# Normalized attention, shared gated MLP and routed top-2 experts with residual

A Trainium2 kernel in raw Bass, and a series of changes to it. Each change is traced through the code, then its result is given.

The kernel loads 4096 tokens into `X` in eight groups, normalizes them and forms attention scores, gate logits and a shared MLP on the tensor, vector and scalar engines. Routing picks two experts per token, and `gpsimd` scatters the token rows into `xslot`, 80 tiles of 128 rows sorted by expert. All engines but `sync` then run `steps`, a software pipeline over those tiles: at step `j` the stages for tiles `j + 1`, `j`, `j - 1`, `j - 2` and `j - 3` run, with two `PS` banks for each stage but the last and eight slots in `RX`, `meta` and `yb`. Nine loop turns of `UN` = 8 steps stand between fixed steps, in which `has` drops tiles outside 0 to 79. Counting semaphores such as `r_tp`, `r_y`, `d_rx` and `d_y` order the stages, and a closing loop adds the two expert rows per token to `X` and stores the sum.

## The inputs

The reference program's inputs, by name, type and shape:

~~~text
L0_attn_x: float32 [16, 256, 128]
L0_attn_Wq: float32 [8, 8]
L0_attn_Wk: float32 [8, 8]
L0_attn_Wv: float32 [8, 8]
L0_ffn_gate_w: float32 [128, 16]
L0_ffn_gate_b: float32 [16]
L0_ffn_w1: float32 [16, 128, 176]
L0_ffn_b1: float32 [16, 176]
L0_ffn_w3: float32 [16, 128, 176]
L0_ffn_b3: float32 [16, 176]
L0_ffn_w2: float32 [16, 176, 128]
L0_ffn_b2: float32 [16, 128]
L0_ffn_sw1: float32 [128, 352]
L0_ffn_sb1: float32 [352]
L0_ffn_sw3: float32 [128, 352]
L0_ffn_sb3: float32 [352]
L0_ffn_sw2: float32 [352, 128]
L0_ffn_sb2: float32 [128]
~~~

## The kernel

This version passes the check below.

~~~python
import concourse.bass as bass
from concourse import mybir
from contextlib import ExitStack
ALU = mybir.AluOpType
ACT = mybir.ActivationFunctionType
AX = mybir.AxisListType
F32 = mybir.dt.float32
BF16 = mybir.dt.bfloat16
I32 = mybir.dt.int32
U32 = mybir.dt.uint32
P = 128
C, T = 16, 256
N = C * T
NT = N // P
GT = 4
NG = NT // GT
GW = GT * P
H, D = 16, 8
NE, F = 16, 176
FH = F // 2
F2 = 2 * F
SF = 352
SCH = [(0, 128), (128, 128), (256, 96)]
NB = len(SCH)
NS = 80
UN = 8
ROW = P + 2
EPS = 1e-5
BIG = 3.0e38
NBIAS = NE * (F2 + P)
K_ID, K_BLK, K_U, K_ONE = 0, 128, 256, 384
K_BO = 512
K_REV = K_BO + H
K_TILE = K_REV + NE
K_TOK = K_TILE + NS
K_PAD = K_TOK + NT
K_EPS = K_PAD + NS
KW = K_EPS + 2
NY = 2 * N + NS * P
class Chain:
    def __init__(self, eng, sem):
        self.eng, self.sem, self.base, self.n = eng, sem, 0, 0
    def did(self, ins):
        ins.then_inc(self.sem, 1)
        self.n += 1
    def sync(self, ins=None):
        if ins is not None:
            self.did(ins)
        self.eng.wait_ge(self.sem, self.base + self.n)
    def turn(self, start, it, per):
        self.base, self.n = start + it * per, 0
    def after(self, total):
        self.base, self.n = 0, total
def build(nc, d):
    ctx = ExitStack()
    with ctx:
        def sb(name, shape, dt=F32):
            return ctx.enter_context(nc.sbuf_tensor(name, shape, dt))
        def sem(name):
            return ctx.enter_context(nc.semaphore(name))
        xslot = nc.dram_tensor("xslot", (NS * P, ROW), F32).ap()
        ydram = nc.dram_tensor("ydram", (NY, P), F32).ap()
        bdram = nc.dram_tensor("bdram", (3, NBIAS), BF16).ap()
        kc = sb("kc", [P, KW])
        ubf = sb("ubf", [P, P], BF16)
        obf = sb("obf", [P, P], BF16)
        X = sb("X", [P, NT, P])
        XR = sb("XR", [P, NT, ROW])
        xnT = sb("xnT", [P, N])
        xns = sb("xns", [P, 2, GT, P])
        xTs = sb("xTs", [P, 2, GW])
        prod = sb("prod", [P, 2, GW])
        st = sb("st", [P, NT, 6])
        mv = sb("mv", [P, 3, NT])
        rstd = sb("rstd", [P, NT])
        xsum = sb("xsum", [P, C])
        wqk = sb("wqk", [P, 3, P])
        wbd = sb("wbd", [P, 3, P])
        mbd = sb("mbd", [P, P])
        gw = sb("gw", [P, NE])
        gb = sb("gb", [P, NE])
        sb2 = sb("sb2", [P, P])
        sw1 = sb("sw1", [P, SF])
        sw3 = sb("sw3", [P, SF])
        sw2 = sb("sw2", [P, NB, P])
        sbc = sb("sbc", [P, NB, 2])
        fw = sb("fw", [P, NS * ROW])
        fill = fw[:, :].rearrange("p (s r) -> p s r", r=ROW)
        w13 = fw[:, 0:NE * F2]
        w2 = fw[0:FH, NE * F2:NE * (F2 + 2 * P)]
        braw = sb("braw", [P, NBIAS // P])
        bres = sb("bres", [P, NBIAS // P])
        bprt = sb("bprt", [P, 3, NBIAS // P], BF16)
        bsp = sb("bsp", [3, NBIAS], BF16)
        Vb = sb("Vb", [P, C, P])
        lg = sb("lg", [P, NT, NE])
        ex = sb("ex", [P, NT, NE])
        sd = sb("sd", [P, C, 2 * H])
        pr = sb("pr", [P, C, 2 * H])
        at = sb("at", [P, 2, 2, P])
        eq = sb("eq", [P, NT, NE])
        lg2 = sb("lg2", [P, NT, NE])
        m1 = sb("m1", [P, NT, NE])
        m2 = sb("m2", [P, NT, NE])
        mbf = sb("mbf", [P, NT, NE], BF16)
        tj = sb("tj", [P, NE, NT])
        gj = sb("gj", [P, NE, NT])
        one = sb("one", [P, NE * NT])
        slot = sb("slot", [P, NT, NE])
        sm = sb("sm", [P, 8, NT])
        se = sb("se", [P, 8, NE])
        ntl = sb("ntl", [P, NE], I32)
        idx = sb("idx", [P, 2, NT], I32)
        ecmp = sb("ecmp", [1, NS, NE])
        emf = sb("emf", [1, NS])
        emi = sb("emi", [1, NS], I32)
        sS = sb("sS", [P, 2, NB, GW])
        sG = sb("sG", [P, 2, NB, GW])
        Qv = sG[:].rearrange("p b c w -> p (b c w)")[:, 0:C * P].rearrange("p (c e) -> p c e", c=C)
        yl = sS[:].rearrange("p b c w -> p (b c w)")[:, 0:4 * GW].rearrange("p (b k w) -> p b k w", b=2, k=2)
        ob = sS[:].rearrange("p b c w -> p (b c w)")[:, 4 * GW:6 * GW].rearrange("p (b w) -> p b w", b=2)
        RX = sb("RX", [P, UN, ROW])
        meta = sb("meta", [P, UN, 2])
        xTs_w = xTs[:].rearrange("p b w -> p (b w)")
        rxT = xTs_w[:, 0:2 * P].rearrange("p (b w) -> p b w", b=2)
        sg = xTs_w[:, 2 * P:2 * P + 2 * F].rearrange("p (b w) -> p b w", b=2)
        ra = xTs_w[:, 2 * P + 2 * F:2 * P + 4 * F].rearrange("p (b w) -> p b w", b=2)
        raT = sb("raT", [FH, 2, 2 * P])
        yb = sb("yb", [P, UN, P])
        PS = ctx.enter_context(nc.psum_tensor("PS", [P, 8, 512], F32))
        MX, MX2, R1, R2, SUM, CW1, CW2 = range(7)
        NEX, TLF, PIN, BAS, OFF = range(5)
        ident = kc[:, K_ID:K_ID + P]
        rev_b = kc[:, K_REV:K_REV + NE].rearrange("p (a e) -> p a e", a=1).to_broadcast([P, NT, NE])
        def over_e(col):
            return col.rearrange("p (t a) -> p t a", a=1).to_broadcast([P, NT, NE])
        l_x = [sem(f"l_x{g}") for g in range(NG)]
        x_in = sem("x_in")
        l_kc, l_ws, l_sh, l_w13, l_w2, l_b = (sem(n) for n in ("l_kc", "l_ws", "l_sh", "l_w13", "l_w2", "l_b"))
        cd, ca, cp = sem("cd"), sem("ca"), sem("cp")
        k_bf, k_wbd, k_mbd, k_bprt = sem("k_bf"), sem("k_wbd"), sem("k_mbd"), sem("k_bprt")
        d_bst, d_bld, d_fill = sem("d_bst"), sem("d_bld"), sem("d_fill")
        s_var, s_std, s_xn, s_xr, s_tp, s_xt, s_xc = (sem(n) for n in ("s_var", "s_std", "s_xn", "s_xr", "s_tp", "s_xt", "s_xc"))
        s_y, s_pr, s_sc = sem("s_y"), sem("s_pr"), sem("s_sc")
        s_lg, s_dl, s_ds, s_exg, s_exa, s_q, s_v, s_vb = (sem(n) for n in ("s_lg", "s_dl", "s_ds", "s_exg", "s_exa", "s_q", "s_v", "s_vb"))
        s_m, s_rk, s_em, s_idx, s_cw = (sem(n) for n in ("s_m", "s_rk", "s_em", "s_idx", "s_cw"))
        s_up, s_sg, s_sm, s_z, s_za = (sem(n) for n in ("s_up", "s_sg", "s_sm", "s_z", "s_za"))
        s_at, s_ax, s_x2 = sem("s_at"), sem("s_ax"), sem("s_x2")
        d_sc = [sem("d_sc0"), sem("d_sc1")]
        d_rx = [sem(f"d_rx{u}") for u in range(UN)]
        d_y = [sem(f"d_y{u}") for u in range(UN)]
        r_meta, r_tp, r_xt, r_up, r_sg, r_a, r_at, r_att, r_dn, r_y = (
            sem(n) for n in ("r_meta", "r_tp", "r_xt", "r_up", "r_sg", "r_a", "r_at", "r_att", "r_dn", "r_y"))
        d_yl = [sem("d_yl0"), sem("d_yl1")]
        d_o = [sem("d_o0"), sem("d_o1")]
        p_gate = sem("p_gate")
        s_f1, s_f2 = sem("s_f1"), sem("s_f2")
        x_v = d["x"].rearrange("(t p) e -> p t e", p=P)
        out_v = d["out"].rearrange("(t p) e -> p t e", p=P)
        y_v = ydram[0:2 * N, :].rearrange("(k t p) e -> k p t e", k=2, p=P)
        xs_v = xslot.rearrange("(s p) r -> s p r", p=P)
        def j_turn(j, u, ahead):
            return loop_it[0] + (u + ahead) // UN
        loop_it = [None]
        def steps(eng, run, chain=None, per=0):
            turns = (NS - 4) // UN
            for j in range(-1, 3):
                run(j, j, True)
            start = chain.n if chain else 0
            with eng.Fori(0, turns) as it:
                loop_it[0] = it
                if chain:
                    chain.turn(start, it, per)
                for u in range(3, 3 + UN):
                    run(it * UN + u, u, False)
            if chain:
                chain.after(start + turns * per)
            for j in range(3 + turns * UN, NS + 4):
                run(j, j, True)
        def has(j, fixed):
            return not fixed or 0 <= j < NS
        block = ctx.enter_context(nc.Block())
        @block.sync
        def _(sp):
            sp.dma_start(kc[:], d["kc"]).then_inc(l_kc, 16)
            for g in range(NG):
                sp.dma_start(X[:, g * GT:(g + 1) * GT, :], x_v[:, g * GT:(g + 1) * GT, :]).then_inc(l_x[g], 16)
                if g == 0:
                    sp.dma_start(wqk[:].rearrange("p a b -> p (a b)"), d["wqk"]).then_inc(l_ws, 16)
                    sp.dma_start(gw[:], d["gate_w"]).then_inc(l_ws, 16)
                    sp.dma_start(gb[:], d["gate_b"].to_broadcast([P, NE])).then_inc(l_ws, 16)
                    sp.dma_start(sb2[:], d["sb2"].to_broadcast([P, P])).then_inc(l_ws, 16)
                    sp.dma_start(braw[:], d["biases"]).then_inc(l_b, 16)
            sp.dma_start(sw1[:], d["sw1"]).then_inc(l_sh, 16)
            sp.dma_start(sw3[:], d["sw3"]).then_inc(l_sh, 16)
            sp.dma_start(sw2[:, 0:2, :], d["sw2"][0:256, :].rearrange("(c p) n -> p c n", p=P)).then_inc(l_sh, 16)
            sp.dma_start(sw2[0:96, 2, :], d["sw2"][256:SF, :]).then_inc(l_sh, 16)
            sp.dma_start(sbc[:, 0:2, :], d["sb_a"]).then_inc(l_sh, 16)
            sp.dma_start(sbc[0:96, 2:3, :], d["sb_b"]).then_inc(l_sh, 16)
            for g in range(NG):
                sp.wait_ge(l_x[g], 16)
                sp.sem_inc(x_in, 1)
            sp.wait_ge(d_fill, 16)
            sp.dma_start(w13, d["w13"]).then_inc(l_w13, 16)
            sp.dma_start(w2, d["w2"]).then_inc(l_w2, 16)
            sp.wait_ge(k_bprt, 1)
            for k in range(3):
                sp.dma_start(bdram[k].rearrange("(p w) -> p w", p=P), bprt[:, k, :]).then_inc(d_bst, 16)
            sp.wait_ge(d_bst, 48)
            sp.dma_start(bsp[:], bdram).then_inc(d_bld, 16)
            sp.wait_ge(d_sc[0], 16 * NT)
            sp.wait_ge(d_sc[1], 16 * NT)
            def load(j, u, turn):
                if turn is not None:
                    sp.wait_ge(r_tp, j - UN + 1)
                    sp.wait_ge(r_meta, j - UN + 1)
                sp.dma_start(RX[:, u, :], xs_v[j]).then_inc(d_rx[u], 16)
            for u in range(UN):
                load(u, u, None)
            with sp.Fori(0, NS // UN - 1) as it:
                for u in range(UN):
                    load((it + 1) * UN + u, u, it)
            for u in range(UN):
                sp.wait_ge(d_y[u], 16 * (NS // UN))
            def fetch(g, b, first):
                if not first:
                    sp.wait_ge(s_f2, g - 1)
                sp.dma_start(yl[:, b, 0, :].rearrange("p (t e) -> p t e", t=GT),
                             y_v[0][:, bass.ds(g * GT, GT), :]).then_inc(d_yl[b], 16)
                sp.dma_start(yl[:, b, 1, :].rearrange("p (t e) -> p t e", t=GT),
                             y_v[1][:, bass.ds(g * GT, GT), :]).then_inc(d_yl[b], 16)
            fetch(0, 0, True)
            fetch(1, 1, True)
            with sp.Fori(0, NG // 2 - 1) as it:
                for b in range(2):
                    fetch(it * 2 + 2 + b, b, False)
            for b in range(2):
                sp.wait_ge(d_o[b], 16 * (NG // 2))
        @block.gpsimd
        def _(pool):
            ch = Chain(pool, cp)
            def gate():
                pool.sem_inc(p_gate, 1)
            pool.memset(one[:], 1.0)
            ch.did(pool.memset(fw[:, :], 0.0))
            pool.wait_ge(l_kc, 16)
            ch.sync()
            ch.did(pool.tensor_copy(fill[:, :, P:P + 1].bitcast(I32),
                                    kc[:, K_PAD:K_PAD + NS].bitcast(I32).rearrange("p (s a) -> p s a", a=1)))
            ch.did(pool.tensor_copy(XR[:, :, P:P + 1].bitcast(I32),
                                    kc[:, K_TOK:K_TOK + NT].bitcast(I32).rearrange("p (s a) -> p s a", a=1)))
            ch.sync()
            pool.dma_start(xslot.rearrange("(p s) r -> p (s r)", p=P),
                           fw[:, :]).then_inc(d_fill, 16)
            with pool.Fori(0, NG // 2) as it:
                for b in range(2):
                    g = it * 2 + b
                    pool.wait_ge(s_xn, g + 1)
                    pool.tensor_copy(XR[:, bass.ds(g * GT, GT), 0:P], xns[:, b]).then_inc(s_xr, 1)
                    pool.wait_ge(s_xt, 2 * g + 2)
                    pool.tensor_copy(xnT[:, bass.ds(g * GW, GW)], xTs[:, b]).then_inc(s_xc, 1)
            pool.tensor_tensor(Qv, xsum[:].rearrange("p (c a) -> p c a", a=1).to_broadcast([P, C, P]),
                               wbd[:, 2:3, :].to_broadcast([P, C, P]), ALU.mult).then_inc(s_q, 1)
            pool.tensor_tensor(X[:], X[:], sb2[:].rearrange("p (a e) -> p a e", a=1).to_broadcast([P, NT, P]),
                               ALU.add).then_inc(s_x2, 1)
            pool.wait_ge(d_fill, 16)
            pool.wait_ge(s_idx, 2)
            for k in range(2):
                pool.wait_ge(s_cw, k + 1)
                for t in range(NT):
                    pool.indirect_dma_start(xslot, bass.IndirectOffsetOnAxis(ap=idx[:, k, t:t + 1], axis=0),
                                            XR[:, t, :], None).then_inc(d_sc[k], 16)
            def run(j, u, fixed):
                if has(j + 1, fixed):
                    v = (u + 1) % UN
                    turn = (j + 1) // UN if fixed else None
                    pool.wait_ge(d_rx[v], 16 * (turn + 1) if fixed else j_turn(j, u, 1) * 16 + 16)
                    pool.wait_ge(d_y[v], 16 * turn if fixed else j_turn(j, u, 1) * 16)
                    gate()
                    pool.tensor_copy(meta[:, v, :], RX[:, v, P:ROW]).then_inc(r_meta, 1)
                if has(j - 3, fixed):
                    v = (u - 3) % UN
                    pool.wait_ge(r_y, j - 2)
                    pool.wait_ge(r_meta, j - 2)
                    gate()
                    pool.indirect_dma_start(ydram, bass.IndirectOffsetOnAxis(ap=meta[:, v, 0:1].bitcast(I32), axis=0),
                                            yb[:, v, :], None).then_inc(d_y[v], 16)
            steps(pool, run)
            with pool.Fori(0, NG // 2) as it:
                for b in range(2):
                    g = it * 2 + b
                    pool.wait_ge(d_yl[b], it * 32 + 32)
                    pool.tensor_tensor(yl[:, b, 0, :], yl[:, b, 0, :], yl[:, b, 1, :], ALU.add).then_inc(s_f1, 1)
        @block.vector
        def _(dve):
            ch = Chain(dve, cd)
            dve.wait_ge(l_kc, 16)
            dve.tensor_copy(ubf[:], kc[:, K_U:K_U + P])
            dve.tensor_copy(obf[:], kc[:, K_ONE:K_ONE + P]).then_inc(k_bf, 1)
            with dve.Fori(0, NG) as g:
                dve.wait_ge(x_in, g + 1)
                for t in range(GT):
                    ins = dve.bn_stats(st[:, bass.ds(g * GT + t, 1), :].rearrange("p a s -> p (a s)"),
                                       X[:, bass.ds(g * GT + t, 1), :].rearrange("p a s -> p (a s)"))
                ch.turn(0, g, 1)
                ch.did(ins)
            ch.after(NG)
            ch.sync()
            me, mo, ve, vo = (st[:, :, k] for k in (1, 4, 2, 5))
            mean, var, dm = mv[:, 0, :], mv[:, 1, :], mv[:, 2, :]
            ch.did(dve.tensor_tensor(dm, me, mo, ALU.subtract))
            ch.did(dve.tensor_tensor(mean, me, mo, ALU.add))
            ch.sync(dve.tensor_tensor(var, ve, vo, ALU.add))
            ch.did(dve.tensor_tensor(dm, dm, dm, ALU.mult))
            ch.did(dve.tensor_scalar(mean, mean, 0.5, None, ALU.mult))
            ch.sync(dve.tensor_scalar(var, var, 1.0 / P, None, ALU.mult))
            dve.scalar_tensor_tensor(out=var, in0=dm, scalar=0.25, in1=var, op0=ALU.mult, op1=ALU.add).then_inc(s_var, 1)
            dve.wait_ge(l_ws, 64)
            dve.tensor_tensor(wbd[:], wqk[:], kc[:, K_BLK:K_BLK + P].rearrange("p (a b) -> p a b", a=1)
                              .to_broadcast([P, 3, P]), ALU.mult).then_inc(k_wbd, 1)
            dve.wait_ge(s_std, 1)
            ch.sync(dve.reciprocal(rstd[:], rstd[:]))
            def norm(g, b, first):
                if not first:
                    dve.wait_ge(s_tp, g - 1)
                    dve.wait_ge(s_xr, g - 1)
                for t in range(GT):
                    ins = dve.tensor_scalar(
                        xns[:, b, t, :], X[:, bass.ds(g * GT + t, 1), :].rearrange("p a s -> p (a s)"),
                        mv[:, 0, bass.ds(g * GT + t, 1)],
                        rstd[:, bass.ds(g * GT + t, 1)], ALU.subtract, ALU.mult)
                ins.then_inc(s_xn, 1)
            def products(g, b, first):
                dve.wait_ge(s_y, g + 1)
                if not first:
                    dve.wait_ge(s_sc, g - 1)
                dve.tensor_tensor(prod[:, b, :], PS[:, 2 + b, :], xTs[:, b, :], ALU.mult).then_inc(s_pr, 1)
            norm(0, 0, True)
            norm(1, 1, True)
            for b in range(2):
                norm(2 + b, b, False)
                products(b, b, True)
            with dve.Fori(1, NG // 2 - 1) as it:
                for b in range(2):
                    norm(it * 2 + 2 + b, b, False)
                    products(it * 2 + b, b, False)
            for b in range(2):
                products(NG - 2 + b, b, False)
            dve.wait_ge(s_sc, NG)
            psL = PS[:, 4, :].rearrange("p (t e) -> p t e", e=NE)
            psS = PS[:, 5, :].rearrange("p (c r) -> p c r", c=C)
            dve.tensor_tensor(lg[:], psL, gb[:].rearrange("p (a e) -> p a e", a=1).to_broadcast([P, NT, NE]),
                              ALU.add).then_inc(s_lg, 1)
            mxa = se[:, 6:8, :].rearrange("p a e -> p (a e)")
            ch.did(dve.tensor_reduce(mxa, psS.rearrange("p c r -> p r c"), AX.X, ALU.max))
            dve.wait_ge(s_lg, 1)
            ch.sync(dve.tensor_reduce(sm[:, MX, :], lg[:], AX.X, ALU.max))
            dve.tensor_tensor(ex[:], lg[:], over_e(sm[:, MX, :]), ALU.subtract).then_inc(s_dl, 1)
            dve.tensor_tensor(sd[:], psS, mxa.rearrange("p (a r) -> p a r", a=1).to_broadcast([P, C, 2 * H]),
                              ALU.subtract).then_inc(s_ds, 1)
            def pick(logits, mx, r, m):
                ch.sync(dve.tensor_tensor(eq[:], logits[:], over_e(sm[:, mx, :]), ALU.is_equal))
                ch.sync(dve.tensor_tensor(eq[:], eq[:], rev_b, ALU.mult))
                ch.sync(dve.tensor_reduce(sm[:, r, :], eq[:], AX.X, ALU.max))
                ch.sync(dve.tensor_tensor(m[:], over_e(sm[:, r, :]), rev_b, ALU.is_equal))
            pick(lg, MX, R1, m1)
            ch.sync(dve.scalar_tensor_tensor(out=lg2[:].rearrange("p t e -> p (t e)"), in0=m1[:].rearrange("p t e -> p (t e)"),
                                             scalar=-BIG, in1=lg[:].rearrange("p t e -> p (t e)"), op0=ALU.mult, op1=ALU.add))
            ch.sync(dve.tensor_reduce(sm[:, MX2, :], lg2[:], AX.X, ALU.max))
            pick(lg2, MX2, R2, m2)
            dve.tensor_tensor(mbf[:], m1[:], m2[:], ALU.add).then_inc(s_m, 1)
            dve.wait_ge(s_exg, 1)
            ch.did(dve.tensor_reduce(sm[:, SUM, :], ex[:], AX.X, ALU.add))
            ch.sync(dve.tensor_tensor(eq[:], ex[:], m2[:], ALU.mult))
            ch.did(dve.tensor_reduce(sm[:, CW2, :], eq[:], AX.X, ALU.add))
            ch.sync(dve.reciprocal(sm[:, CW1, :], sm[:, SUM, :]))
            ch.did(dve.tensor_tensor(sm[:, CW2, :], sm[:, CW2, :], sm[:, CW1, :], ALU.mult))
            dve.tensor_copy(XR[:, :, P + 1:P + 2], sm[:, CW1, :].rearrange("p (t a) -> p t a", a=1)).then_inc(s_cw, 1)
            dve.wait_ge(s_rk, 1)
            ch.sync(dve.tensor_copy(tj[:], PS[:, 7, :].rearrange("p (t e) -> p e t", e=NE)))
            tjf, gjf = tj[:].rearrange("p e t -> p (e t)"), gj[:].rearrange("p e t -> p (e t)")
            ch.did(dve.tensor_tensor_scan(gjf, one[:], tjf, 0.0, ALU.mult, ALU.add))
            ch.sync(dve.tensor_reduce(se[:, NEX, :], tj[:], AX.X, ALU.add))
            ch.did(dve.tensor_tensor(gj[:], gj[:], tj[:], ALU.subtract))
            ch.sync(dve.tensor_scalar(ntl[:], se[:, NEX, :], 127.0, None, ALU.add))
            ch.sync(dve.tensor_scalar(ntl[:], ntl[:], 7, None, ALU.arith_shift_right))
            ch.sync(dve.tensor_copy(se[:, TLF, :], ntl[:]))
            ch.sync(dve.tensor_tensor_scan(se[:, PIN, :], one[:, 0:NE], se[:, TLF, :], 0.0, ALU.mult, ALU.add))
            ch.sync(dve.tensor_tensor(se[:, BAS, :], se[:, PIN, :], se[:, TLF, :], ALU.subtract))
            ch.sync(dve.scalar_tensor_tensor(out=se[:, OFF, :], in0=se[:, BAS, :], scalar=float(P),
                                             in1=gj[:, :, 0], op0=ALU.mult, op1=ALU.subtract))
            ch.sync(dve.tensor_tensor(slot[:], gj[:].rearrange("p e t -> p t e"),
                                      se[:, OFF:OFF + 1, :].to_broadcast([P, NT, NE]), ALU.add))
            ch.sync(dve.tensor_tensor(slot[:], slot[:], PS[:, 6, :].rearrange("p (t e) -> p t e", e=NE), ALU.add))
            ch.did(dve.tensor_tensor(eq[:], slot[:], m1[:], ALU.mult))
            ch.sync(dve.tensor_tensor(lg2[:], slot[:], m2[:], ALU.mult))
            ch.did(dve.tensor_reduce(sm[:, R1, :], eq[:], AX.X, ALU.add))
            ch.sync(dve.tensor_reduce(sm[:, R2, :], lg2[:], AX.X, ALU.add))
            dve.tensor_copy(idx[:, 0, :], sm[:, R1, :]).then_inc(s_idx, 1)
            dve.tensor_copy(idx[:, 1, :], sm[:, R2, :]).then_inc(s_idx, 1)
            ch.sync(dve.tensor_tensor(
                ecmp[:], kc[0:1, K_TILE:K_TILE + NS].rearrange("p (s a) -> p s a", a=1).to_broadcast([1, NS, NE]),
                se[0:1, PIN:PIN + 1, :].to_broadcast([1, NS, NE]), ALU.is_ge))
            ch.sync(dve.tensor_reduce(emf[:], ecmp[:], AX.X, ALU.add))
            dve.tensor_scalar(emi[:], emf[:], float(NE - 1), None, ALU.min).then_inc(s_em, 1)
            dve.wait_ge(l_b, 16)
            ch.sync(dve.tensor_copy(bprt[:, 0, :], braw[:]))
            ch.sync(dve.tensor_tensor(bres[:], braw[:], bprt[:, 0, :], ALU.subtract))
            ch.sync(dve.tensor_copy(bprt[:, 1, :], bres[:]))
            ch.sync(dve.tensor_tensor(bres[:], bres[:], bprt[:, 1, :], ALU.subtract))
            dve.tensor_copy(bprt[:, 2, :], bres[:]).then_inc(k_bprt, 1)
            def gated(g, b):
                for c, (_, m) in enumerate(SCH):
                    dve.wait_ge(s_sg, 2 * (g * NB + c) + 2)
                    dve.tensor_tensor(sS[0:m, b, c, :], sS[0:m, b, c, :], sG[0:m, b, c, :], ALU.mult).then_inc(s_sm, 1)
            def add_z(g, b):
                dve.wait_ge(s_z, g + 1)
                v = X[:, bass.ds(g * GT, GT), :].rearrange("p t e -> p (t e)")
                dve.tensor_tensor(v, PS[:, 4 + b, :], v, ALU.add).then_inc(s_za, 1)
            gated(0, 0)
            gated(1, 1)
            dve.wait_ge(s_x2, 1)
            add_z(0, 0)
            add_z(1, 1)
            dve.wait_ge(d_sc[0], 16 * NT)
            rowno = XR[:, :, P:P + 1].bitcast(I32)
            ch.did(dve.tensor_scalar(rowno, rowno, N, None, ALU.add))
            dve.wait_ge(cd, ch.n)
            dve.tensor_copy(XR[:, :, P + 1:P + 2], sm[:, CW2, :].rearrange("p (t a) -> p t a", a=1)).then_inc(s_cw, 1)
            dve.wait_ge(s_exa, 1)
            asum = se[:, 4:6, :].rearrange("p a e -> p (a e)")
            ch.sync(dve.tensor_reduce(asum, pr[:].rearrange("p c r -> p r c"), AX.X, ALU.add))
            ch.sync(dve.reciprocal(asum, asum))
            ch.sync(dve.tensor_tensor(pr[:], pr[:], asum.rearrange("p (a r) -> p a r", a=1).to_broadcast([P, C, 2 * H]), ALU.mult))
            dve.wait_ge(s_vb, C // GT)
            dve.wait_ge(s_za, 2)
            start = ch.n
            with dve.Fori(0, C) as c:
                ch.turn(start, c, 2)
                prv = pr[:, bass.ds(c, 1), :].rearrange("p a (b h) -> p (a b) h", b=2).rearrange(
                    "p b (h a) -> p b h a", a=1).to_broadcast([P, 2, H, D])
                vbv = Vb[:, bass.ds(c, 1), :].rearrange("p a (h e) -> p a h e", h=H).to_broadcast([P, 2, H, D])
                ch.sync(dve.tensor_tensor(at[:, 0].rearrange("p b (h e) -> p b h e", h=H), prv, vbv, ALU.mult))
                xv = X[:, bass.ds(c * 2, 2), :]
                ch.sync(dve.tensor_tensor(xv, xv, at[:, 0], ALU.add))
            ch.after(start + 2 * C)
            with dve.Fori(1, NG // 2) as it:
                for b in range(2):
                    gated(it * 2 + b, b)
                for b in range(2):
                    add_z(it * 2 + b, b)
            def run(j, u, fixed):
                if has(j - 0, fixed):
                    b = u % 2
                    dve.wait_ge(r_sg, j + 1)
                    dve.wait_ge(r_at, max(j - 1, 0) if fixed else j - 1)
                    dve.tensor_tensor(ra[:, b, :], sg[:, b, :], PS[:, 2 + b, F:F2], ALU.mult).then_inc(r_a, 1)
                if has(j - 2, fixed):
                    b, v = u % 2, (u - 2) % UN
                    dve.wait_ge(r_dn, j - 1)
                    dve.wait_ge(r_meta, j - 1)
                    if not fixed:
                        dve.wait_ge(d_y[v], j_turn(j, u, -2) * 16)
                    elif j - 2 >= UN:
                        dve.wait_ge(d_y[v], 16 * ((j - 2) // UN))
                    dve.tensor_scalar(yb[:, v, :], PS[:, 6 + b, 0:P], meta[:, v, 1:2], None, ALU.mult).then_inc(r_y, 1)
            steps(dve, run)
            with dve.Fori(0, NG // 2) as it:
                for b in range(2):
                    g = it * 2 + b
                    dve.wait_ge(s_f1, g + 1)
                    dve.wait_ge(d_o[b], it * 16)
                    dve.tensor_tensor(ob[:, b, :], yl[:, b, 0, :],
                                      X[:, bass.ds(g * GT, GT), :].rearrange("p t e -> p (t e)"), ALU.add).then_inc(s_f2, 1)
        @block.scalar
        def _(act):
            act.wait_ge(s_var, 1)
            act.wait_ge(l_kc, 16)
            act.activation(rstd[:], mv[:, 1, :], ACT.Sqrt,
                           bias=kc[:, K_EPS:K_EPS + 1]).then_inc(s_std, 1)
            act.wait_ge(k_mbd, 1)
            act.activation(mbd[:], PS[:, 6, 0:P], ACT.Copy).then_inc(k_mbd, 1)
            def out_xt(g, b, first):
                act.wait_ge(s_tp, g + 1)
                if not first:
                    act.wait_ge(s_y, g - 1)
                    act.wait_ge(s_pr, g - 1)
                    act.wait_ge(s_xc, g - 1)
                for k in range(2):
                    act.activation(xTs[:, b, k * T:(k + 1) * T], PS[:, b, k * T:(k + 1) * T], ACT.Copy,
                                   accum_out=xsum[:, bass.ds(g * 2 + k, 1)]).then_inc(s_xt, 1)
            out_xt(0, 0, True)
            out_xt(1, 1, True)
            with act.Fori(1, NG // 2) as it:
                for b in range(2):
                    out_xt(it * 2 + b, b, False)
            act.wait_ge(s_dl, 1)
            act.activation(ex[:].rearrange("p t e -> p (t e)"), ex[:].rearrange("p t e -> p (t e)"), ACT.Exp).then_inc(s_exg, 1)
            act.wait_ge(s_ds, 1)
            act.activation(pr[:].rearrange("p c r -> p (c r)"), sd[:].rearrange("p c r -> p (c r)"), ACT.Exp,
                           scale=float(P) ** -0.5).then_inc(s_exa, 1)
            for q, bank in enumerate((6, 7, 4, 5)):
                act.wait_ge(s_v, q + 1)
                act.activation(Vb[:, GT * q:GT * q + GT, :].rearrange("p c e -> p (c e)"), PS[:, bank, :],
                               ACT.Copy).then_inc(s_vb, 1)
            def gates(g, b, first):
                for c, (_, m) in enumerate(SCH):
                    k = c % 2 if b == 0 else (c + 1) % 2
                    act.wait_ge(s_up, g * NB + c + 1)
                    if not first:
                        act.wait_ge(s_z, g - 1)
                    act.activation(sS[0:m, b, c, :], PS[0:m, k, :], ACT.Silu, bias=sbc[0:m, c, 0:1]).then_inc(s_sg, 1)
                    act.activation(sG[0:m, b, c, :], PS[0:m, 2 + k, :], ACT.Identity, bias=sbc[0:m, c, 1:2]).then_inc(s_sg, 1)
            act.wait_ge(l_sh, 96)
            gates(0, 0, True)
            gates(1, 1, True)
            with act.Fori(1, NG // 2) as it:
                for b in range(2):
                    gates(it * 2 + b, b, False)
            def run(j, u, fixed):
                if has(j + 1, fixed):
                    b = (u + 1) % 2
                    act.wait_ge(r_tp, j + 2)
                    act.wait_ge(r_up, max(j, 0) if fixed else j)
                    act.activation(rxT[:, b, :], PS[:, b, 0:P], ACT.Copy).then_inc(r_xt, 1)
                if has(j, fixed):
                    b = u % 2
                    act.wait_ge(r_up, j + 1)
                    act.wait_ge(r_a, max(j - 1, 0) if fixed else j - 1)
                    act.activation(sg[:, b, :], PS[:, 2 + b, 0:F], ACT.Silu).then_inc(r_sg, 1)
                if has(j - 1, fixed):
                    b = (u - 1) % 2
                    act.wait_ge(r_at, j)
                    act.wait_ge(r_dn, max(j - 2, 0) if fixed else j - 2)
                    act.activation(raT[:, b, :], PS[0:FH, 4 + b, 0:2 * P], ACT.Copy).then_inc(r_att, 1)
            steps(act, run)
            with act.Fori(0, NG // 2) as it:
                for b in range(2):
                    g = it * 2 + b
                    act.wait_ge(s_f2, g + 1)
                    act.dma_start(out_v[:, bass.ds(g * GT, GT), :], ob[:, b, :].rearrange("p (t e) -> p t e", t=GT)).then_inc(d_o[b], 16)
        @block.tensor
        def _(pe):
            pe.wait_ge(k_wbd, 1)
            pe.matmul(PS[:, 6, 0:P], wbd[:, 0, :], wbd[:, 1, :], start=True, stop=True).then_inc(k_mbd, 1)
            pe.wait_ge(l_ws, 64)
            pe.wait_ge(k_mbd, 2)
            def turn(g, b, first):
                pe.wait_ge(s_xn, g + 1)
                if not first:
                    pe.wait_ge(s_xt, 2 * g - 2)
                for t in range(GT):
                    ins = pe.transpose(PS[:, b, t * P:(t + 1) * P], xns[:, b, t, :], ident)
                ins.then_inc(s_tp, 1)
            def project(g, b, first):
                pe.wait_ge(s_xt, 2 * g + 2)
                if not first:
                    pe.wait_ge(s_pr, g - 1)
                for t in range(GT):
                    pe.matmul(PS[:, 4, bass.ds((g * GT + t) * NE, NE)], xTs[:, b, t * P:(t + 1) * P], gw[:],
                              start=True, stop=True)
                pe.matmul(PS[:, 2 + b, :], mbd[:], xTs[:, b, :], start=True, stop=True).then_inc(s_y, 1)
            def scores(g, b):
                pe.wait_ge(s_pr, g + 1)
                for t in range(GT):
                    ins = pe.matmul(PS[:, 5, bass.ds((g * GT + t) * H, H)], prod[:, b, t * P:(t + 1) * P],
                                    kc[:, K_BO:K_BO + H], start=True, stop=True)
                ins.then_inc(s_sc, 1)
            def groups(it, first):
                for b in range(2):
                    turn(it * 2 + b, b, first)
                for b in range(2):
                    project(it * 2 + b, b, first)
                for b in range(2):
                    scores(it * 2 + b, b)
            groups(0, True)
            with pe.Fori(1, NG // 2) as it:
                groups(it, False)
            pe.wait_ge(s_q, 1)
            for q, bank in enumerate((6, 7, 4, 5)):
                if bank == 4:
                    pe.wait_ge(s_lg, 1)
                    pe.wait_ge(s_ds, 1)
                pe.matmul(PS[:, bank, :], kc[:, K_ONE:K_ONE + P], Qv[:, GT * q:GT * q + GT, :].rearrange("p c e -> p (c e)"),
                          start=True, stop=True).then_inc(s_v, 1)
            def up(g, b, first):
                for c, (f, m) in enumerate(SCH):
                    k = c % 2 if b == 0 else (c + 1) % 2
                    n = g * NB + c
                    if not (first and b == 0 and c < 2):
                        pe.wait_ge(s_sg, 2 * n - 2)
                    xv = xnT[:, bass.ds(g * GW, GW)]
                    pe.matmul(PS[0:m, k, :], sw1[:, f:f + m], xv, start=True, stop=True)
                    pe.matmul(PS[0:m, 2 + k, :], sw3[:, f:f + m], xv, start=True, stop=True).then_inc(s_up, 1)
            def down(g, b, first):
                pe.wait_ge(s_sm, g * NB + NB)
                if not first:
                    pe.wait_ge(s_za, g - 1)
                for t in range(GT):
                    for c, (_, m) in enumerate(SCH):
                        ins = pe.matmul(PS[:, 4 + b, t * P:(t + 1) * P], sS[0:m, b, c, t * P:(t + 1) * P],
                                        sw2[0:m, c, :], start=(c == 0), stop=(c == NB - 1))
                ins.then_inc(s_z, 1)
            pe.wait_ge(s_xc, NG)
            pe.wait_ge(l_sh, 96)
            up(0, 0, True)
            up(1, 1, True)
            pe.wait_ge(k_bf, 1)
            pe.wait_ge(s_m, 1)
            pe.wait_ge(s_vb, C // GT)
            mk = mbf[:].rearrange("p t e -> p (t e)")
            pe.matmul(PS[:, 6, :], ubf[:], mk, start=True, stop=True)
            pe.matmul(PS[:, 7, :], obf[:], mk, start=True, stop=True).then_inc(s_rk, 1)
            down(0, 0, True)
            down(1, 1, True)
            with pe.Fori(1, NG // 2) as it:
                for b in range(2):
                    up(it * 2 + b, b, False)
                for b in range(2):
                    down(it * 2 + b, b, False)
            pe.wait_ge(l_w13, 16)
            pe.wait_ge(l_w2, 16)
            pe.wait_ge(d_bld, 16)
            pe.wait_ge(s_em, 1)
            pe.wait_ge(s_sg, 2 * NG * NB)
            pe.wait_ge(s_za, NG)
            def expert(j):
                if isinstance(j, int):
                    return pe.value_load(emi[0:1, j:j + 1], min_val=0, max_val=NE - 1)
                return pe.value_load(emi[0:1, bass.ds(j, 1)], min_val=0, max_val=NE - 1)
            def run(j, u, fixed):
                if has(j + 1, fixed):
                    b, v = (u + 1) % 2, (u + 1) % UN
                    pe.wait_ge(d_rx[v], 16 * ((j + 1) // UN + 1) if fixed else j_turn(j, u, 1) * 16 + 16)
                    pe.wait_ge(r_xt, max(j, 0) if fixed else j)
                    pe.transpose(PS[:, b, 0:P], RX[:, v, 0:P], ident).then_inc(r_tp, 1)
                if has(j, fixed):
                    b = u % 2
                    e = expert(j)
                    pe.wait_ge(r_xt, j + 1)
                    pe.wait_ge(r_a, max(j - 1, 0) if fixed else j - 1)
                    pe.matmul(PS[:, 2 + b, 0:F2], obf[0:3, :], bsp[:, bass.ds(e * F2, F2)], start=True, stop=False)
                    pe.matmul(PS[:, 2 + b, 0:F2], rxT[:, b, :], w13[:, bass.ds(e * F2, F2)], start=False,
                              stop=True).then_inc(r_up, 1)
                if has(j - 1, fixed):
                    b = (u - 1) % 2
                    pe.wait_ge(r_a, j)
                    pe.wait_ge(r_att, max(j - 2, 0) if fixed else j - 2)
                    pe.transpose(PS[0:FH, 4 + b, 0:P], ra[:, b, 0:FH], ident)
                    pe.transpose(PS[0:FH, 4 + b, P:2 * P], ra[:, b, FH:F], ident).then_inc(r_at, 1)
                if has(j - 2, fixed):
                    b = u % 2
                    e = expert(j - 2)
                    pe.wait_ge(r_att, j - 1)
                    pe.wait_ge(r_y, max(j - 3, 0) if fixed else j - 3)
                    pe.matmul(PS[:, 6 + b, 0:P], obf[0:3, :], bsp[:, bass.ds(e * P + NE * F2, P)], start=True, stop=False)
                    for k in range(2):
                        ins = pe.matmul(PS[:, 6 + b, 0:P], raT[:, b, k * P:(k + 1) * P],
                                        w2[:, bass.ds(e * 2 * P + k * P, P)], start=False, stop=(k == 1))
                    ins.then_inc(r_dn, 1)
            steps(pe, run)
def constants():
    import numpy as np
    k = np.zeros((P, KW), np.float32)
    i, j = np.arange(P)[:, None], np.arange(P)[None, :]
    k[:, K_ID:K_ID + P] = i == j
    k[:, K_BLK:K_BLK + P] = i // D == j // D
    k[:, K_U:K_U + P] = i < j
    k[:, K_ONE:K_ONE + P] = 1
    k[:, K_BO:K_BO + H] = i // D == np.arange(H)[None, :]
    k[:, K_REV:K_REV + NE] = NE - np.arange(NE)
    k[:, K_TILE:K_TILE + NS] = np.arange(NS)
    kb = k.view(np.int32)
    kb[:, K_TOK:K_TOK + NT] = i + P * np.arange(NT)[None, :]
    kb[:, K_PAD:K_PAD + NS] = 2 * N + i * NS + np.arange(NS)[None, :]
    k[:, K_EPS] = EPS
    return k
def arrays_of(inp):
    import numpy as np
    a = {n: np.asarray(v) for n, v in inp.items()}
    f = "L0_ffn_"
    w13 = np.concatenate([a[f + "w1"], a[f + "w3"]], axis=2)
    b13 = np.concatenate([a[f + "b1"], a[f + "b3"]], axis=1)
    r = {
        "x": a["L0_attn_x"].reshape(N, P),
        "kc": constants(),
        "wqk": np.concatenate([np.tile(a["L0_attn_Wq"], (H, H)), np.tile(a["L0_attn_Wk"], (H, H)),
                               np.tile(a["L0_attn_Wv"].T, (H, H))], axis=1),
        "gate_w": a[f + "gate_w"], "gate_b": a[f + "gate_b"].reshape(1, NE),
        "sb2": a[f + "sb2"].reshape(1, P),
        "biases": np.concatenate([b13.reshape(-1), a[f + "b2"].reshape(-1)]).reshape(P, NBIAS // P),
        "sw1": a[f + "sw1"], "sw3": a[f + "sw3"], "sw2": a[f + "sw2"],
        "sb_a": np.stack([a[f + "sb1"][:256].reshape(2, P).T, a[f + "sb3"][:256].reshape(2, P).T], axis=2),
        "sb_b": np.stack([a[f + "sb1"][256:], a[f + "sb3"][256:]], axis=1)[:, None, :],
        "w13": w13.transpose(1, 0, 2).reshape(P, NE * F2),
        "w2": a[f + "w2"].reshape(NE, 2, FH, P).transpose(2, 0, 1, 3).reshape(FH, NE * 2 * P),
    }
    return {n: np.ascontiguousarray(v) for n, v in r.items()}
def program(arrays):
    import concourse.bacc as bacc
    nc = bacc.Bacc("TRN2", target_bir_lowering=False, num_devices=1)
    d = {n: nc.dram_tensor(f"in_{n}", v.shape, mybir.dt.from_np(v.dtype), kind="ExternalInput").ap()
         for n, v in arrays.items()}
    d["out"] = nc.dram_tensor("out_0", (N, P), F32, kind="ExternalOutput").ap()
    build(nc, d)
    return nc
def kernel(**inputs):
    from concourse.bass_utils import run_bass_kernel_spmd
    arrays = arrays_of(inputs)
    nc = program(arrays)
    r = run_bass_kernel_spmd(nc, [{f"in_{n}": v for n, v in arrays.items()}], core_ids=[0])
    return r.results[0]["out_0"].reshape(C, T, P)
~~~

## The check

Each version is built for the chip and then run in the instruction-level simulator with its race detector on. The run must end, and the outputs must be finite and agree with the reference within bounds. A version can fail by a data race (a PSUM bank conflict among them), a semaphore race, a deadlock, NaN or inf, wrong values, a read of memory that it has not written, or a refusal by the build. The simulator fills memory that was never written with NaN and refuses most reads of bytes that still belong to an earlier tile.

## Change 1, to the kernel above

~~~diff
--- before.py
+++ after.py
@@ -465,13 +465,17 @@
                         dve.wait_ge(d_y[v], 16 * ((j - 2) // UN))
                     dve.tensor_scalar(yb[:, v, :], PS[:, 6 + b, 0:P], meta[:, v, 1:2], None, ALU.mult).then_inc(r_y, 1)
             steps(dve, run)
-            with dve.Fori(0, NG // 2) as it:
+            def close(it, first):
                 for b in range(2):
                     g = it * 2 + b
                     dve.wait_ge(s_f1, g + 1)
-                    dve.wait_ge(d_o[b], it * 16)
+                    if not first:
+                        dve.wait_ge(d_o[b], it * 16)
                     dve.tensor_tensor(ob[:, b, :], yl[:, b, 0, :],
                                       X[:, bass.ds(g * GT, GT), :].rearrange("p t e -> p (t e)"), ALU.add).then_inc(s_f2, 1)
+            close(0, True)
+            with dve.Fori(1, NG // 2) as it:
+                close(it, False)
         @block.scalar
         def _(act):
             act.wait_ge(s_var, 1)
@@ -696,17 +700,16 @@
         "w2": a[f + "w2"].reshape(NE, 2, FH, P).transpose(2, 0, 1, 3).reshape(FH, NE * 2 * P),
     }
     return {n: np.ascontiguousarray(v) for n, v in r.items()}
-def program(arrays):
-    import concourse.bacc as bacc
-    nc = bacc.Bacc("TRN2", target_bir_lowering=False, num_devices=1)
+def program(nc, arrays):
     d = {n: nc.dram_tensor(f"in_{n}", v.shape, mybir.dt.from_np(v.dtype), kind="ExternalInput").ap()
          for n, v in arrays.items()}
     d["out"] = nc.dram_tensor("out_0", (N, P), F32, kind="ExternalOutput").ap()
     build(nc, d)
-    return nc
 def kernel(**inputs):
+    import concourse.bacc as bacc
     from concourse.bass_utils import run_bass_kernel_spmd
     arrays = arrays_of(inputs)
-    nc = program(arrays)
+    nc = bacc.Bacc("TRN2", target_bir_lowering=False, num_devices=1)
+    program(nc, arrays)
     r = run_bass_kernel_spmd(nc, [{f"in_{n}": v for n, v in arrays.items()}], core_ids=[0])
     return r.results[0]["out_0"].reshape(C, T, P)
~~~

The first turn of the closing vector loop becomes a call `close(0, True)` without the wait on `d_o[b]`, and `kernel` now creates `nc` and passes it to `program`. Two things are to be checked: whether `ob[:, b, :]` needs no wait on `d_o[b]` for groups 0 and 1, and whether the loop from 1 keeps the `s_f1`, `d_o` and `s_f2` counts matched to `g`.

`ob` is columns `4 * GW` to `6 * GW` of `sS`, that is `sS[:, 1, 1]` and `sS[:, 1, 2]`. Their last readers are the `down` matmuls of group 7, which raise `s_z` to 8; the vector engine has waited for that in `add_z` before it reaches `close`. The only reader of `ob` is the scalar queue's store, and the store of group `g` is issued after `s_f2` reaches `g + 1`. Before groups 0 and 1 are written no store from their slots exists, and the dropped wait asked for `it * 16` = 0. Both writes are free to go.

`close(0, True)` covers `g` = 0 and 1; the loop runs `it` = 1 to 3, so `g` = 2 to 7. Each waits for `s_f1` at `g + 1` and for `d_o[b]` at 16, 32 or 48, which is exactly the `it` earlier stores from slot `b`. Eight groups raise `s_f2` to 8, as the store and `fetch` waits count on. `kernel` creates `nc`, and `program` fills that same object.

Verdict: it passes the check.

Result: the version passed the check.

## Change 2, on top of change 1

~~~diff
--- before.py
+++ after.py
@@ -164,10 +164,10 @@
         loop_it = [None]
         def steps(eng, run, chain=None, per=0):
             turns = (NS - 4) // UN
-            for j in range(-1, 3):
+            for j in range(-1, 3 + UN):
                 run(j, j, True)
             start = chain.n if chain else 0
-            with eng.Fori(0, turns) as it:
+            with eng.Fori(1, turns) as it:
                 loop_it[0] = it
                 if chain:
                     chain.turn(start, it, per)
@@ -700,16 +700,17 @@
         "w2": a[f + "w2"].reshape(NE, 2, FH, P).transpose(2, 0, 1, 3).reshape(FH, NE * 2 * P),
     }
     return {n: np.ascontiguousarray(v) for n, v in r.items()}
-def program(nc, arrays):
+def program(arrays):
+    import concourse.bacc as bacc
+    nc = bacc.Bacc("TRN2", target_bir_lowering=False, num_devices=1)
     d = {n: nc.dram_tensor(f"in_{n}", v.shape, mybir.dt.from_np(v.dtype), kind="ExternalInput").ap()
          for n, v in arrays.items()}
     d["out"] = nc.dram_tensor("out_0", (N, P), F32, kind="ExternalOutput").ap()
     build(nc, d)
+    return nc
 def kernel(**inputs):
-    import concourse.bacc as bacc
     from concourse.bass_utils import run_bass_kernel_spmd
     arrays = arrays_of(inputs)
-    nc = bacc.Bacc("TRN2", target_bir_lowering=False, num_devices=1)
-    program(nc, arrays)
+    nc = program(arrays)
     r = run_bass_kernel_spmd(nc, [{f"in_{n}": v for n, v in arrays.items()}], core_ids=[0])
     return r.results[0]["out_0"].reshape(C, T, P)
~~~

The first turn of the loop in `steps` is unrolled into fixed steps, so the loop starts at 1, and `program` again creates and returns `nc`. Two things are to be checked: whether the fixed steps from 3 to 10 wait on the same `d_rx` and `d_y` values as the loop's turn 0, and whether the loop's first step is `j` = 11 with `j_turn` values matching its tiles.

In fixed steps 3 to 10 the tile `j + 1` runs from 4 to 11, and `turn` is `(j + 1) // UN`: 0 up to tile 7, 1 from tile 8. Pool thus waits for 16 and then 32 on `d_rx[v]`, and for 0 and then 16 on `d_y[v]`. The loop's turn 0 in the version it starts from used `j_turn(j, u, 1)` = `0 + (u + 1) // UN`, the same numbers; the tensor engine's `d_rx` wait agrees too. On the vector engine tile `j - 2` reaches 8 at step 10, where both forms ask `d_y[0]` for 16. For earlier tiles the loop asked for 0 and the fixed form has no wait.

The loop now starts at `it` 1, `u` 3, so `j` = 11. Tile 12 has `j_turn` 1 + 4 // 8 = 1: two loads in slot 4 and one scatter, that of tile 4. Vector tile 9 has 1 + 1 // 8 = 1: the scatter of tile 1 frees `yb` slot 1. No caller passes `chain`, so its counts are untouched. `program` returns the `nc` that `kernel` runs.

Verdict: it passes the check.

Result: the version passed the check.

## Change 3, to the kernel above

~~~diff
--- before.py
+++ after.py
@@ -175,7 +175,7 @@
                     run(it * UN + u, u, False)
             if chain:
                 chain.after(start + turns * per)
-            for j in range(3 + turns * UN, NS + 4):
+            for j in range(2 + turns * UN, NS + 4):
                 run(j, j, True)
         def has(j, fixed):
             return not fixed or 0 <= j < NS
~~~

The tail of `steps` now begins at `2 + turns * UN` instead of `3 + turns * UN`, while the prologue and the loop are unchanged. Two things are to be checked: whether every `j` from -1 to `NS + 3` is run exactly once on each engine, and whether the counts of `r_tp`, `r_xt`, `r_up` and `r_y` still equal the tiles finished that the waits in `run` assume.

`turns * UN` is 72. The loop's last step, `it` 8 and `u` 10, is `j` = 74, and the tail now begins at `2 + 72` = 74. Step 74 therefore runs twice on every engine that calls `steps`.

In the repeat the tensor engine transposes tile 75 again into `PS[:, b, 0:P]` with `b` = 1. Its waits are `d_rx[3]` at 160, which the ten loads of that slot supply, and `r_xt` at 74. That count covers the scalar copies of tiles 0 to 73. The first transpose of tile 75 is read from bank 1 by the scalar copy that makes `r_xt` 76. Of the scalar counts, the tensor engine's other waits in its first step 74 reach only `r_xt` 75 and `r_att` 73, both raised before that copy; its vector counts there, `r_a` 74 and `r_y` 71, also rest on scalar work before it. A matrix write and a scalar read of bank 1 are unordered, which the Trainium skill's page "PSUM — Partial Sum Buffer" describes as a collision.

A second fault follows: the repeat makes `r_tp` 77, so the scalar wait for tile 76 passes without tile 76. That is step 75; the transpose is the first tensor instruction of the repeat.

Verdict: it fails with a data race.

Result: the version failed with a data race.

~~~text
PsumBankConflict: PSUM bank conflict (core 0): PE WRITE(PS) and the earlier Activation READ(PS) both use PSUM bank 1, partitions 0-31, and nothing orders them: the earlier instruction is Activation instruction #295 and engine PE is only synchronized with Activation instructions through #294. Two engines may not access one 2048-byte PSUM bank within the same 32-partition quadrant at the same time, reads included and whether or not their bytes overlap (here partitions 0-127 on Activation and 0-127 on PE): the bank is one single-ported RAM per partition and the hardware does not arbitrate. On trn2 the NEFF runs to completion and NRT reports TRAINIUM_NC_ERROR_TYPE_PSUM_COLLISION (NRT_EXEC_COMPLETED_WITH_ERR, code 1004), a colliding read can return corrupted data and a colliding Activation or DVE write is mostly dropped; measured for every pairing of a PE write, an Activation read or write and a DVE read or write in one block, clean across quadrants and across banks. Order the two with a semaphore wait, or put them on different banks. (neuron-cc's scheduler fences such pairs, in a pass concourse does not run; Tile serializes the accesses to each PSUM bank.)
[cut]
~~~
